# A change to a kernel

A Trainium2 kernel in raw Bass. Each change is traced through the code before it is run; then its result is given, and at the end why.

## The inputs

From the reference program:

~~~python
kernel_name = 'mk_rec_standalone_d1_rec_r8_9eeb9f'
~~~

The reference program's inputs, by name, type and shape:

~~~text
r_dx: float32 [512, 13]
r_sx: int32 [512, 26]
L0_rec_emb_table: float32 [26, 12500, 64]
L0_rec_att_w_W: float32 [64, 64]
L0_rec_att_w_b: float32 [64]
L0_rec_att_d_W: float32 [64, 1]
L0_rec_att_d_b: float32 [1]
L0_rec_bn_gamma: float32 [77]
L0_rec_bn_beta: float32 [77]
L0_rec_w1: float32 [77, 256]
L0_rec_b1: float32 [256]
L0_rec_w2: float32 [256, 128]
L0_rec_b2: float32 [128]
L0_rec_w3: float32 [128, 64]
L0_rec_b3: float32 [64]
L0_rec_wf: float32 [64, 1]
L0_rec_bf: float32 [1]
~~~

## The kernel

This version passes the check below. Parts that the changes do not touch are left out, as marked.

~~~python
import concourse.bass as bass
from concourse import mybir
from contextlib import ExitStack
F32 = mybir.dt.float32
I32 = mybir.dt.int32
ALU = mybir.AluOpType
ACT = mybir.ActivationFunctionType
AX = mybir.AxisListType
B, F, V, D, A, ND = 512, 26, 12500, 64, 64, 13
# ... lines 10 to 35 stand in the diff
        def sb(name, shape, dt=F32):
            return ctx.enter_context(nc.sbuf_tensor(name, shape, dt))
        def ps(name, shape):
            return ctx.enter_context(nc.psum_tensor(name, shape, F32))
        def sem(name):
            return ctx.enter_context(nc.semaphore(name))
        ident = sb("ident", [128, 128])
        att_w2 = sb("att_w2", [128, A])
        att_bias = sb("att_bias", [128, 1])
        att_d_slide = sb("att_d_slide", [128, 2 * (K - 1) + Q])
        score_bias = sb("score_bias", [128, 1])
        w1_sb = sb("w1_sb", [FEA, H1])
        w2_sb = sb("w2_sb", [128, H1 // 128, H2])
        w3_sb = sb("w3_sb", [H2, H3])
        wf_sb = sb("wf_sb", [H3, 1])
        b1_sb = sb("b1_sb", [128, H1 // 128])
        b2_sb = sb("b2_sb", [H2, 1])
        b3_sb = sb("b3_sb", [H3, 1])
        bf_sb = sb("bf_sb", [1, 1])
# ... lines 55 to 69 stand in the diff
        neg_max = sb("neg_max", [128, 2])
        expd = sb("expd", [128, NPAIR])
# ... lines 72 to 82 stand in the diff
        h1 = sb("h1", [128, H1 // 128, B])
        h2 = sb("h2", [H2, B])
        h3 = sb("h3", [H3, B])
        prob = sb("prob", [1, B])
        z_ps = ps("z_ps", [128, 4, 512])
        s_ps = ps("s_ps", [128, 512])
        g_ps = ps("g_ps", [128, 512])
        tr_ps = [ps(f"tr_ps{i}", [128, 512]) for i in range(2)]
        l2_ps, l3_ps = (g_ps, tr_ps[0]), (tr_ps[1], s_ps)
        sx_loaded = sem("sx_loaded")
        consts_made = sem("consts_made")
        zeros_made = sem("zeros_made")
        att_loaded = sem("att_loaded")
        dense_loaded = sem("dense_loaded")
# ... lines 97 to 103 stand in the diff
        z_ready = sem("z_ready")
        hid_ready = sem("hid_ready")
        scored = sem("scored")
        max_step = sem("max_step")
        exp_done = sem("exp_done")
        inv_done = sem("inv_done")
        skew_done = sem("skew_done")
# ... lines 111 to 117 stand in the diff
        dx_turned = sem("dx_turned")
        dx_ready = sem("dx_ready")
        feat_ready = sem("feat_ready")
        stats_done = sem("stats_done")
# ... lines 122 to 124 left out
        feat_n_ready = [sem(f"feat_n_ready{h}") for h in range(H)]
        l1_done = [sem(f"l1_done{h}") for h in range(H)]
        h1_ready = [[sem(f"h1_ready{h}{m}") for m in range(H1 // 128)] for h in range(H)]
        l2_done = [sem(f"l2_done{h}") for h in range(H)]
        h2_ready = [sem(f"h2_ready{h}") for h in range(H)]
        l3_done = [sem(f"l3_done{h}") for h in range(H)]
        h3_ready = [sem(f"h3_ready{h}") for h in range(H)]
# ... lines 132 to 168 stand in the diff
                sp.dma_start(att_bias[p:p + D, :], att_wb.rearrange("(a n) -> a n", n=1)).then_inc(att_loaded, 16)
            sp.wait_ge(zeros_made, 1)
            for h in range(H):
                p = h * D
                sp.dma_start(att_d_slide[p:p + D, 2 * (K - 1) + h:2 * (K - 1) + h + 1],
                             att_d).then_inc(att_loaded, 16)
            sp.dma_start(score_bias[:, :], att_db.partition_broadcast(128)).then_inc(att_loaded, 16)
            sp.dma_start(w1_sb[:, :], w1).then_inc(dense_loaded, 16)
            sp.dma_start(w2_sb[:, :, :], w2.rearrange("(m p) n -> p m n", p=128)).then_inc(dense_loaded, 16)
            sp.dma_start(w3_sb[:, :], w3).then_inc(dense_loaded, 16)
            sp.dma_start(wf_sb[:, :], wf).then_inc(dense_loaded, 16)
            for m in range(H1 // 128):
                sp.dma_start(b1_sb[:, m:m + 1],
                             b1[m * 128:(m + 1) * 128].rearrange("(p n) -> p n", n=1)).then_inc(dense_loaded, 16)
            sp.dma_start(b2_sb[:, :], b2.rearrange("(p n) -> p n", n=1)).then_inc(dense_loaded, 16)
            sp.dma_start(b3_sb[:, :], b3.rearrange("(p n) -> p n", n=1)).then_inc(dense_loaded, 16)
            sp.dma_start(bf_sb[:, :], bf.rearrange("(p n) -> p n", n=1)).then_inc(dense_loaded, 16)
# ... lines 186 to 236 stand in the diff
                    pe.wait_ge(prod_ready, (u + 1) * 2)
                if n >= 2:
                    pe.wait_ge(hid_ready, n - 1)
                cols = prod[:, u % PROD_RING, :, :].rearrange("p (k c) n -> p k (c n)", k=2)
                for h in range(H):
                    rows = slice(h * D, (h + 1) * D)
                    for kk in range(2):
# ... lines 244 to 277 stand in the diff
                        m = 4 * (n // 2 - lo) + 2 * h + n % 2
                        mm = nc.tensor.matmul(g_bank(q)[D * h:D * (h + 1), j * C * F:(j + 1) * C * F],
                                              emb[:, n, h, :],
# ... lines 281 to 328 stand in the diff
                for m in range(H1 // 128):
                    nc.tensor.matmul(z_ps[:, 2 * h + m, 0:BH], w1_sb[:, m * 128:(m + 1) * 128],
                                     feat_n[:, h * BH:(h + 1) * BH], start=True, stop=True).then_inc(l1_done[h], 1)
            for h in range(H):
                for m in range(H1 // 128):
                    pe.wait_ge(h1_ready[h][m], 1)
                    mm = nc.tensor.matmul(l2_ps[h][:, 0:BH], w2_sb[:, m, :], h1[:, m, h * BH:(h + 1) * BH],
                                          start=(m == 0), stop=(m == H1 // 128 - 1))
                mm.then_inc(l2_done[h], 1)
            for h in range(H):
                pe.wait_ge(h2_ready[h], 1)
                nc.tensor.matmul(l3_ps[h][0:H3, 0:BH], w3_sb[:, :], h2[:, h * BH:(h + 1) * BH],
                                 start=True, stop=True).then_inc(l3_done[h], 1)
            for h in range(H):
                pe.wait_ge(h3_ready[h], 1)
                nc.tensor.matmul(z_ps[0:1, h, 0:BH], wf_sb[:, :], h3[:, h * BH:(h + 1) * BH],
                                 start=True, stop=True).then_inc(logit_done[h], 1)
        @block.scalar
        def _(act):
            def spread(v):
# ... lines 349 to 356 stand in the diff
                    act.wait_ge(scored, u - (HID_RING - 1))
                act.wait_ge(z_ready, n + 1)
                nc.scalar.activation(hid[:, u % HID_RING, :, lo:lo + width],
                                     z_ps[:, 2 * (n % 2):2 * (n % 2) + 2, 0:width], ACT.Relu,
                                     bias=att_bias[:, :], scale=1.0).then_inc(hid_ready, 1)
            def exponentials(b):
                act.wait_ge(max_step, (b + 1) * 2)
                if b > 0:
# ... lines 365 to 390 stand in the diff
            def relu_bias(dst, src, bias, ready):
                nc.scalar.activation(dst, src, ACT.Relu, bias=bias, scale=1.0).then_inc(ready, 1)
            for h in range(H):
                act.wait_ge(l1_done[h], 1)
                relu_bias(h1[:, 0, h * BH:(h + 1) * BH], z_ps[:, 2 * h, 0:BH], b1_sb[:, 0:1], h1_ready[h][0])
            act.wait_ge(l2_done[1], 1)
            relu_bias(h2[:, BH:B], l2_ps[1][:, 0:BH], b2_sb[:, :], h2_ready[1])
            act.wait_ge(l3_done[1], 1)
# ... lines 399 to 428 stand in the diff
                if v >= PROD_RING:
                    dve.wait_ge(z_ready, (v - PROD_RING + 1) * NR)
                t = tr_ps[v % 2][:, :]
                left = bass.AP(t.tensor, t.offset, [list(t.ap)[0], [Q, X], [0, NDELTA], [1, F]])
                e = emb_t[:, v, :, :]
                right = bass.AP(e.tensor, e.offset + 1, [list(e.ap)[0], [FW, X], [1, NDELTA], [1, F]])
                slot = prod[:, v % PROD_RING, :, :]
                nc.vector.tensor_tensor(slot[:, :, 0:NFULL].rearrange("p x (s i) -> p x s i", i=F), left, right,
                                        ALU.mult).then_inc(prod_ready, 1)
                nc.vector.tensor_tensor(slot[:, :, NFULL:NPAIR],
                                        t[:, 0:X * Q].rearrange("p (x j) -> p x j", j=Q)[:, :, 0:F // 2],
                                        e[:, :, F // 2:F], ALU.mult).then_inc(prod_ready, 1)
            def maxima(b):
                dve.wait_ge(scored, BLOCKS[b][1])
                nc.vector.tensor_reduce(neg_max[:, 0:1], s_ps[:, 0:NPAIR], AX.X, ALU.max, negate=True).then_inc(max_step, 1)
                dve.wait_ge(max_step, b * 2 + 1)
                nc.vector.scalar_tensor_tensor(out=neg_max[:, 1:2], in0=neg_max[:, 0:1], scalar=score_bias[:, :],
                                               in1=score_bias[:, :], op0=ALU.subtract, op1=ALU.add).then_inc(max_step, 1)
            def weights(b):
                dve.wait_ge(exp_done, b + 1)
                nc.vector.reciprocal(denom[:, 1:2], denom[:, 0:1]).then_inc(inv_done, 1)
                dve.wait_ge(inv_done, b + 1)
                if b > 0:
                    dve.wait_ge(compact_ready, b)
                base = att_skew[:, :, :]
                part = list(base.ap)[0]
                full = bass.AP(base.tensor, base.offset + 1, [part, [1, NDELTA], [FW + 1, F]])
                half = bass.AP(base.tensor, base.offset + F // 2, [part, [FW + 1, F // 2]])
                nc.vector.tensor_scalar(full, expd[:, 0:NFULL].rearrange("p (s i) -> p s i", i=F),
# ... lines 458 to 467 stand in the diff
            def pooling(q):
# ... lines 469 to 486 stand in the diff
                dve.wait_ge(feat_ready, (t + 1) * H)
                for h in range(H):
# ... lines 489 to 526 stand in the diff
            nc.vector.reciprocal(bn_tmp[:, 1:2], bn_tmp[:, 0:1]).then_inc(bn_step, 1)
            dve.wait_ge(bn_step, 2)
            nc.vector.tensor_tensor(bn_tmp[:, 2:3], bn_tmp[:, 1:2], gamma_sb[:, :], ALU.mult).then_inc(bn_step, 1)
            nc.vector.tensor_scalar(bn_tmp[:, 3:4], bn_mv[:, 0:1], -1.0, None, ALU.mult).then_inc(neg_mean, 1)
            dve.wait_ge(neg_mean, 1)
            dve.wait_ge(bn_step, 3)
            nc.vector.scalar_tensor_tensor(out=bn_tmp[:, 4:5], in0=bn_tmp[:, 2:3], scalar=bn_tmp[:, 3:4],
                                           in1=beta_sb[:, :], op0=ALU.mult, op1=ALU.add).then_inc(bn_step, 1)
            dve.wait_ge(bn_step, 4)
            for h in range(H):
                nc.vector.tensor_scalar(feat_n[:, h * BH:(h + 1) * BH], feat[:, h * BH:(h + 1) * BH], bn_tmp[:, 2:3],
                                        bn_tmp[:, 4:5], ALU.mult, ALU.add).then_inc(feat_n_ready[h], 1)
            def relu_bias(dst, src, bias, ready):
                nc.vector.tensor_scalar(dst, src, bias, 0.0, ALU.add, ALU.max).then_inc(ready, 1)
            for h in range(H):
                dve.wait_ge(l1_done[h], 2)
                relu_bias(h1[:, 1, h * BH:(h + 1) * BH], z_ps[:, 2 * h + 1, 0:BH], b1_sb[:, 1:2], h1_ready[h][1])
            dve.wait_ge(l2_done[0], 1)
            relu_bias(h2[:, 0:BH], l2_ps[0][:, 0:BH], b2_sb[:, :], h2_ready[0])
            dve.wait_ge(l3_done[0], 1)
            relu_bias(h3[:, 0:BH], l3_ps[0][0:H3, 0:BH], b3_sb[:, :], h3_ready[0])
# ... lines 548 to 550 left out
def kernel(**inputs):
# ... lines 552 to 556 left out
    for name in _INS:
        a = np.ascontiguousarray(inputs[name])
        arrays[f"in_{name}"] = a
        args.append(nc.dram_tensor(f"in_{name}", a.shape, mybir.dt.from_np(a.dtype), kind="ExternalInput").ap())
    args.append(nc.dram_tensor("out_prob", (B,), F32, kind="ExternalOutput").ap())
# ... lines 562 to 564 left out
~~~

## The check

Each version is built for the chip and then run in the instruction-level simulator with its race detector on. The run must end, and the outputs must be finite and agree with the reference within bounds. A version can fail by a data race, a semaphore race, a deadlock, NaN or inf, wrong values, a read of memory that it has not written, or a refusal by the build. The simulator fills memory that was never written with NaN and refuses most reads of bytes that still belong to an earlier tile.

## Change 1, to the kernel above

~~~diff
--- before.py
+++ after.py
@@ -10,26 +10,43 @@
 H1, H2, H3 = 256, 128, 64
 FEA = D + ND
 EPS = 1e-5
-H, C, K, T = 2, 4, 16, 4
+H, C, K = 2, 4, 16
 BH = B // H
 Q = 32
 NDELTA = F // 2 - 1
 NFULL = NDELTA * F
 NPAIR = F * (F - 1) // 2
 FW = F + NDELTA
-NU = T * K // 2
+NS = 2
+KM = 26
+SPARE = Q - F
+EXTRA = KM * SPARE // F
+UM, UE = KM // 2, EXTRA // 2
+NU = NS * (UM + UE)
 X = 2 * C
 CS = NPAIR + 1
 UC = C * CS
 ROUNDS = ((0, 436), (436, 436), (872, 432))
 NR = len(ROUNDS)
 PROD_RING, HID_RING = 3, 2
-BLOCKS = ((0, 8), (8, 16), (16, 24), (24, 28), (28, 32))
+NG = NS * H * KM
+N_EXTRA = NS * H * C * EXTRA
+EXTRA_AT = (7, 13, 19, 25, 29, 31)
+MAIN_AT = tuple(v for v in range(NU) if v not in EXTRA_AT)
+NEEDS = tuple(s * UM + ((x + 1) * 2 * F - 1) // (2 * SPARE) for s in range(NS) for x in range(UE))
+BLOCKS = ((0, 6), (6, 12), (12, 18), (18, 24), (24, 28), (28, 32))
 LAST = len(BLOCKS) - 1
+NPOS = NU // 2
 NQ = NU // 2
-BATCH = 2 * 2 * C
-FIRST_ROWS = 32
-assert T * K * H * C == B and C * Q == 128 and H * D == 128 and NFULL + F // 2 == NPAIR
+BATCH = 2 * X
+GROUP_A = 224
+assert NU * X * H == B and C * Q == 128 and H * D == 128 and NFULL + F // 2 == NPAIR
+assert EXTRA * F == KM * SPARE and N_EXTRA + NG * C == B
+def column(v):
+    if v in EXTRA_AT:
+        n = EXTRA_AT.index(v)
+        return X * n if n < 4 else GROUP_A + 16 + X * (n - 4)
+    return 4 * X + X * MAIN_AT.index(v)
 def afm_kernel(nc, dx, sx, table, att_w, att_wb, att_d, att_db, gamma, beta,
                w1, b1, w2, b2, w3, b3, wf, bf, out):
     with ExitStack() as ctx:
@@ -55,15 +72,18 @@
         gamma_sb = sb("gamma_sb", [FEA, 1])
         beta_sb = sb("beta_sb", [FEA, 1])
         eps_sb = sb("eps_sb", [FEA, 1])
-        dx_rows = sb("dx_rows", [128, T, FEA])
-        sx_raw = sb("sx_raw", [128, C, F], I32)
-        field_base = sb("field_base", [128, F], I32)
-        sx_wrap = sb("sx_wrap", [128, C, F])
-        sx_pos = sb("sx_pos", [128, C, F])
-        sx_clip = sb("sx_clip", [128, C, F])
-        rows_f = sb("rows_f", [128, C, Q])
-        rows_all = sb("rows_all", [128, 128], I32)
-        emb = sb("emb", [128, T * K, H, D])
+        dx_rows = sb("dx_rows", [128, 2 * H, FEA])
+        sx_raw = sb("sx_raw", [NG, C, Q], I32)
+        field_flat = sb("field_flat", [1, EXTRA, F], I32)
+        field_base = sb("field_base", [128, Q], I32)
+        sx_wrap = sb("sx_wrap", [NG, C, Q])
+        sx_pos = sb("sx_pos", [NG, C, Q])
+        sx_clip = sb("sx_clip", [NG, C, Q])
+        rows_f = sb("rows_f", [NG, C, Q])
+        rows_all = sb("rows_all", [128, NG], I32)
+        emb = sb("emb", [128, 2 * NU, H, D])
+        extra_t = sb("extra_t", [128, NS, C, KM * SPARE])
+        extra_stage = sb("extra_stage", [128, 2, C, Q])
         emb_t = sb("emb_t", [128, NU, X, FW])
         prod = sb("prod", [128, PROD_RING, X, CS])
         hid = sb("hid", [128, HID_RING, H, UC])
@@ -72,11 +92,12 @@
         denom = sb("denom", [128, 2])
         att_skew = sb("att_skew", [128, F, FW])
         att_compact = sb("att_compact", [128, Q, F])
+        att_last = sb("att_last", [128, F, Q])
         att_diag = sb("att_diag", [128, 2, Q, C, F])
-        pooled_i = sb("pooled_i", [128, 2, BATCH, F])
+        pooled_i = sb("pooled_i", [128, 2 * BATCH, F])
         pooled = sb("pooled", [128, BH])
         feat = sb("feat", [FEA, B])
-        bn_raw = sb("bn_raw", [FEA, T * H, 6])
+        bn_raw = sb("bn_raw", [FEA, 2 * H, 6])
         bn_mv = sb("bn_mv", [FEA, 2])
         bn_tmp = sb("bn_tmp", [FEA, 5])
         feat_n = sb("feat_n", [FEA, B])
@@ -97,7 +118,13 @@
         rows_step = sem("rows_step")
         rows_turned = sem("rows_turned")
         rows_ready = sem("rows_ready")
-        gathered = [sem(f"gathered{u}") for u in range(NU)]
+        base_made = sem("base_made")
+        base_loaded = sem("base_loaded")
+        gathered = [sem(f"gathered{m}") for m in range(NS * UM)]
+        extra_ready = sem("extra_ready")
+        staged = sem("staged")
+        unturned = sem("unturned")
+        rows_back = sem("rows_back")
         turned = sem("turned")
         emb_t_ready = sem("emb_t_ready")
         prod_ready = sem("prod_ready")
@@ -111,7 +138,6 @@
         fold_done = sem("fold_done")
         diag_ready = sem("diag_ready")
         compact_ready = sem("compact_ready")
-        spread_ready = sem("spread_ready")
         g_ready = sem("g_ready")
         g_used = sem("g_used")
         pooled_done = sem("pooled_done")
@@ -132,37 +158,47 @@
         logit_done = [sem(f"logit_done{h}") for h in range(H)]
         prob_ready = sem("prob_ready")
         stored = sem("stored")
-        WARM_GATHER, WARM_SOFTMAX, WARM_NORM = 12, 16, 18
-        N_ATT, N_DENSE = 16 * 7, 16 * 13
-        DX_AT = 2
-        TURN_AT = {1: (0, 1), 2: (1, 1), 30: (29, 1), 31: (30, 1)}
-        for v in range(3, 30):
-            TURN_AT[v] = (v - 1, 0)
-        def turns_at(u, place):
-            return [v for v in range(1, NU) if TURN_AT[v] == (u, place)]
-        def block_of(u):
-            return next(b for b, (lo, hi) in enumerate(BLOCKS) if lo <= u < hi)
-        def block_ended(u):
-            return next((b for b, (_, hi) in enumerate(BLOCKS) if hi == u), None)
-        POOL_AT = {}
-        for b in range(LAST):
-            lo, hi = BLOCKS[b]
-            for i, q in enumerate(range(lo // 2, hi // 2)):
-                POOL_AT.setdefault(hi + 4 + i if b < LAST - 1 else NU, []).append(q)
-        LAST_Q = BLOCKS[LAST][0] // 2
-        OWN_Q = BLOCKS[LAST - 1][0] // 2
-        G_BANK = {OWN_Q: tr_ps[0][:, :], OWN_Q + 1: tr_ps[1][:, :], LAST_Q: z_ps[:, 0, :], LAST_Q + 1: z_ps[:, 1, :]}
-        WARM_BANK = z_ps[:, 3, :]
+        WARM_GATHER, WARM_SOFTMAX, WARM_NORM = 12, 12, 18
+        N_ATT, N_DENSE = 16 * 7, 16 * (11 + 6 * H)
+        TURN_AT = {1: (0, "T"), 2: (0, "P"), 3: (0, "E"), 4: (1, "P"), 5: (1, "E"), 6: (2, "P"), 7: (2, "E")}
+        for v in range(8, NU):
+            TURN_AT[v] = (v // 2 - 1, "P" if v in EXTRA_AT else "T")
+        TURN_AT[NU - 1] = (NPOS - 2, "E")
+        UNTURN_AT = {v: (v // 2 - 1, "T") for v in EXTRA_AT}
+        UNTURN_AT[EXTRA_AT[0]], UNTURN_AT[NU - 1] = (2, "P"), (NPOS - 2, "P")
+        STAGE_AT = {v: (v // 2 - 2, "E") for v in EXTRA_AT}
+        STAGE_AT[NU - 1] = (NPOS - 2, "T")
+        DX_PAIR = 2
+        POOL_AT = {(6, "P"): [0], (7, "P"): [1], (8, "P"): [2], (9, "P"): [3], (10, "P"): [4], (11, "P"): [5],
+                   (12, "P"): [6], (13, "T"): [7], (13, "P"): [8], (14, "P"): [9], (15, "T"): [10], (15, "P"): [11]}
+        OWN_Q, LAST_Q = BLOCKS[LAST - 1][0] // 2, BLOCKS[LAST][0] // 2
+        G_BANK = {10: tr_ps[0][:, :], 12: tr_ps[1][:, :], 13: g_ps[:, :]}
+        WARM_BANK = tr_ps[0][:, :]
+        def at(table, p, place):
+            return [v for v in sorted(table) if table[v] == (p, place)]
+        def block_of(v):
+            return next(b for b, (lo, hi) in enumerate(BLOCKS) if lo <= v < hi)
+        def block_ended(p):
+            return next((b for b, (_, hi) in enumerate(BLOCKS) if hi == 2 * p), None)
         def g_bank(q):
             return G_BANK.get(q, g_ps[:, :])
-        def diag_piece(copy, b, c, half, ready):
-            part = 2 * (BLOCKS[b][1] - BLOCKS[b][0])
-            quad, m = slice(Q * c, Q * (c + 1)), slice(half * part, (half + 1) * part)
-            copy(att_diag[quad, b % 2, m, c, :], att_compact[quad, m, :]).then_inc(ready, 1)
+        def diag_piece(copy, b, c, ready):
+            quad, m = slice(Q * c, Q * c + F), 4 * (BLOCKS[b][1] - BLOCKS[b][0])
+            copy(att_diag[quad, b % 2, 0:m, c, :], att_compact[quad, 0:m, :]).then_inc(ready, 16)
+        def extra_sx(i):
+            rows = sx[i * C * EXTRA:(i + 1) * C * EXTRA, :].rearrange("(c e) f -> c (e f)", c=C)
+            return rows.rearrange("c (k q) -> k c q", q=SPARE)
         block = ctx.enter_context(nc.Block())
         @block.sync
         def _(sp):
-            sp.dma_start(sx_raw[:, :, :], sx.rearrange("(g c) f -> g c f", c=C)).then_inc(sx_loaded, 16)
+            sp.dma_start(sx_raw[:, :, 0:F], sx[N_EXTRA:B, :].rearrange("(g c) f -> g c f", c=C)).then_inc(sx_loaded, 16)
+            for i in range(2):
+                sp.dma_start(sx_raw[i * KM:(i + 1) * KM, :, F:Q], extra_sx(i)).then_inc(sx_loaded, 16)
+            sp.wait_ge(base_made, 1)
+            for i in range(NS * H):
+                sp.dma_start(field_base[i * KM:(i + 1) * KM, F:Q],
+                             field_flat[:, :, :].rearrange("a e f -> a (e f)").rearrange("a (k q) -> a k q", q=SPARE)
+                             ).then_inc(base_loaded, 16)
             for h in range(H):
                 p = h * D
                 sp.dma_start(att_w2[p:p + D, :], att_w).then_inc(att_loaded, 16)
@@ -186,51 +222,76 @@
             sp.dma_start(gamma_sb[:, :], gamma.rearrange("(p n) -> p n", n=1)).then_inc(dense_loaded, 16)
             sp.dma_start(beta_sb[:, :], beta.rearrange("(p n) -> p n", n=1)).then_inc(dense_loaded, 16)
             sp.wait_ge(zeros_made, 2)
-            for hh in range(2):
-                sp.dma_start(dx_rows[:, 2 * hh:2 * hh + 2, D:FEA],
-                             dx.rearrange("(t p) n -> p t n", p=128)[:, 2 * hh:2 * hh + 2, :]).then_inc(dense_loaded, 16)
-            for b in range(LAST):
+            for h in range(H):
+                for i, lo, hi in ((0, 0, 24), (1, 24, 32), (1, 240, 256)):
+                    first = 0 if lo != 240 else 2
+                    rows = dx[(i * H + h) * C * EXTRA:(i * H + h + 1) * C * EXTRA, :].rearrange("(c e) n -> e c n", c=C)
+                    sp.dma_start(dx_rows[lo % 128:lo % 128 + hi - lo, 2 * h + lo // 128, D:FEA],
+                                 rows[first:first + (hi - lo) // C, :, :]).then_inc(dense_loaded, 16)
+                for i, lo, hi in ((0, 32, 128), (0, 128, 136), (1, 136, 240)):
+                    row = N_EXTRA + (i * H + h) * KM * C + lo - (32, 136)[i]
+                    sp.dma_start(dx_rows[lo % 128:lo % 128 + hi - lo, 2 * h + lo // 128, D:FEA],
+                                 dx[row:row + hi - lo, :]).then_inc(dense_loaded, 16)
+            for b in range(LAST - 1):
                 sp.wait_ge(compact_ready, b + 1)
                 if b == 0:
-                    sp.wait_ge(zeros_made, 5)
+                    sp.wait_ge(zeros_made, 6)
                 elif b > 1:
                     sp.wait_ge(g_ready, BLOCKS[b - 1][0] // 2)
-                used = 4 * (BLOCKS[b][1] - BLOCKS[b][0])
                 for c in range(C):
-                    quad = slice(Q * c, Q * (c + 1))
-                    sp.dma_start(att_diag[quad, b % 2, 0:used, c, :], att_compact[quad, 0:used, :]).then_inc(diag_ready, 16)
+                    diag_piece(sp.dma_start, b, c, diag_ready)
             sp.wait_ge(prob_ready, H)
-            sp.dma_start(out.rearrange("(a n) -> a n", a=1), prob[:, :]).then_inc(stored, 16)
-            sp.wait_ge(stored, 16)
+            p2 = prob[:, :].rearrange("a (h n) -> a h n", h=H)
+            main = out[N_EXTRA:B].rearrange("(a s h n) -> a s h n", a=1, s=NS, h=H)
+            for i, lo in ((0, 32), (1, 136)):
+                sp.dma_start(main[:, i], p2[:, :, lo:lo + KM * C]).then_inc(stored, 16)
+            extra = out[0:N_EXTRA].rearrange("(a s h c e) -> a s h e c", a=1, s=NS, h=H, c=C)
+            for h in range(H):
+                for i, first, lo, hi in ((0, 0, 0, 24), (1, 0, 24, 32), (1, 2, 240, 256)):
+                    sp.dma_start(extra[:, i, h, first:first + (hi - lo) // C, :],
+                                 p2[:, h, lo:hi].rearrange("a (e c) -> a e c", c=C)).then_inc(stored, 16)
+            sp.wait_ge(stored, 16 * (NS + 3 * H))
         @block.gpsimd
         def _(pool):
-            nc.gpsimd.iota(field_base[:, :], pattern=[[V, F]], base=0, channel_multiplier=0).then_inc(consts_made, 1)
+            nc.gpsimd.iota(field_flat[:, :, :], pattern=[[0, EXTRA], [V, F]], base=0, channel_multiplier=0).then_inc(base_made, 1)
+            nc.gpsimd.iota(field_base[:, 0:F], pattern=[[V, F]], base=0, channel_multiplier=0).then_inc(consts_made, 1)
             nc.gpsimd.memset(ident[:, :], 0.0).then_inc(consts_made, 1)
             nc.gpsimd.memset(eps_sb[:, :], EPS).then_inc(consts_made, 1)
             pool.wait_ge(consts_made, 3)
             nc.gpsimd.affine_select(out=ident[:, :], in_=ident[:, :], compare_op=ALU.not_equal, fill=1.0,
                                     base=0, pattern=[[-1, 128]], channel_multiplier=1).then_inc(consts_made, 1)
-            for n in range(T * K):
-                for h in range(H):
-                    g = n * H + h
-                    if g == 0:
-                        pool.wait_ge(rows_ready, 1)
-                    elif g == FIRST_ROWS:
-                        pool.wait_ge(rows_ready, 2)
-                    nc.gpsimd.indirect_dma_start(
-                        emb[:, n, h, :], None, table.rearrange("f v d -> (f v) d"),
-                        bass.IndirectOffsetOnAxis(ap=rows_all[:, g:g + 1], axis=0),
-                    ).then_inc(gathered[n // 2], 16)
+            for m, v in enumerate(MAIN_AT):
+                for kk in range(2):
+                    for h in range(H):
+                        g = (m // UM * H + h) * KM + 2 * (m % UM) + kk
+                        if (m, kk, h) == (0, 0, 0):
+                            pool.wait_ge(rows_ready, 1)
+                        elif (m, kk, h) == (UM, 0, 0):
+                            pool.wait_ge(rows_ready, 2)
+                        nc.gpsimd.indirect_dma_start(
+                            emb[:, 2 * v + kk, h, :], None, table.rearrange("f v d -> (f v) d"),
+                            bass.IndirectOffsetOnAxis(ap=rows_all[:, g:g + 1], axis=0),
+                        ).then_inc(gathered[m], 16)
         @block.tensor
         def _(pe):
             def turn(v):
-                pe.wait_ge(gathered[v], 2 * H * 16)
+                if v in EXTRA_AT:
+                    pe.wait_ge(rows_back, EXTRA_AT.index(v) + 1)
+                else:
+                    pe.wait_ge(gathered[MAIN_AT.index(v)], 2 * H * 16)
                 if v >= 2:
                     pe.wait_ge(prod_ready, (v - 1) * 2)
                 for kk in range(2):
                     last = nc.tensor.transpose(tr_ps[v % 2][:, kk * 128:(kk + 1) * 128],
                                                emb[:, 2 * v + kk, :, :].rearrange("p h d -> p (h d)"), ident[:, :])
                 last.then_inc(turned, 1)
+            def unturn(v):
+                pe.wait_ge(staged, EXTRA_AT.index(v) + 1)
+                pe.wait_ge(prod_ready, (v - 1) * 2)
+                for kk in range(2):
+                    last = nc.tensor.transpose(tr_ps[v % 2][:, kk * 128:(kk + 1) * 128],
+                                               extra_stage[:, kk, :, :].rearrange("p c j -> p (c j)"), ident[:, :])
+                last.then_inc(unturned, 1)
             def hidden(u, r):
                 n, (lo, width) = u * NR + r, ROUNDS[r]
                 if r == 0:
@@ -244,34 +305,32 @@
                         mm = nc.tensor.matmul(z_ps[kk * A:(kk + 1) * A, 2 * (n % 2) + h, 0:width], att_w2[rows, :],
                                               cols[rows, kk, lo:lo + width], start=True, stop=True)
                 mm.then_inc(z_ready, 1)
-            def scores(u, h):
+            def scores(u):
                 b = block_of(u)
                 lo, hi = BLOCKS[b]
-                if h == 0:
-                    pe.wait_ge(hid_ready, (u + 1) * NR)
-                    if u == lo and b > 0:
-                        pe.wait_ge(exp_done, b)
-                w = 2 * (u - lo) + h
-                for c in range(C):
-                    mm = nc.tensor.matmul(s_ps[Q * c:Q * (c + 1), 0:NPAIR],
-                                          att_d_slide[:, 2 * (K - 1 - w):2 * (K - 1 - w) + Q],
-                                          hid[:, u % HID_RING, h, c * CS:c * CS + NPAIR],
-                                          start=(u == lo and h == 0), stop=(u == hi - 1 and h == 1))
-                if h == 1:
-                    mm.then_inc(scored, 1)
+                pe.wait_ge(hid_ready, (u + 1) * NR)
+                if u == lo and b > 0:
+                    pe.wait_ge(exp_done, b)
+                for h in range(H):
+                    w = 2 * (u - lo) + h
+                    for c in range(C):
+                        mm = nc.tensor.matmul(s_ps[Q * c:Q * (c + 1), 0:NPAIR],
+                                              att_d_slide[:, 2 * (K - 1 - w):2 * (K - 1 - w) + Q],
+                                              hid[:, u % HID_RING, h, c * CS:c * CS + NPAIR],
+                                              start=(u == lo and h == 0), stop=(u == hi - 1 and h == 1))
+                mm.then_inc(scored, 1)
             def pool_batch(q):
                 b = block_of(2 * q)
                 lo = BLOCKS[b][0]
-                if b == LAST:
-                    pe.wait_ge(spread_ready, 2 * C)
-                else:
-                    pe.wait_ge(diag_ready, (b + 1) * 16 * C)
+                pe.wait_ge(diag_ready, (b + 1) * 16 * C)
                 if q == 0:
                     pe.wait_ge(dx_ready, 1)
-                elif q < OWN_Q:
-                    pe.wait_ge(g_used, q)
-                elif q < LAST_Q:
+                elif q == 10:
+                    pe.wait_ge(prod_ready, (NU - 1) * 2)
+                elif q == 12:
                     pe.wait_ge(prod_ready, NU * 2)
+                else:
+                    pe.wait_ge(g_used, {11: 10, 13: 12}.get(q, q))
                 for j in range(4):
                     n = 4 * q + j
                     for h in range(H):
@@ -281,48 +340,64 @@
                                               att_diag[:, b % 2, m, :, :].rearrange("p c i -> p (c i)"),
                                               start=True, stop=True)
                 mm.then_inc(g_ready, 1)
+            def pool_last():
+                lo, hi = BLOCKS[LAST]
+                pe.wait_ge(compact_ready, LAST + 1)
+                for n in range(2 * lo, 2 * hi):
+                    for h in range(H):
+                        m = 4 * (n // 2 - lo) + 2 * h + n % 2
+                        for c in range(C):
+                            j = (n - 2 * lo) * F
+                            mm = nc.tensor.matmul(z_ps[D * h:D * (h + 1), c, j:j + F], emb[Q * c:Q * c + F, n, h, :],
+                                                  att_last[Q * c:Q * c + F, :, m], start=True, stop=True)
+                mm.then_inc(g_ready, 1)
             def turn_dx():
                 pe.wait_ge(dense_loaded, N_DENSE)
-                for t in range(T):
+                for t in range(2 * H):
                     mm = nc.tensor.transpose(g_ps[0:FEA, t * 128:(t + 1) * 128], dx_rows[:, t, :], ident[:, :])
                 mm.then_inc(dx_turned, 1)
             def keep_warm(n, bank):
                 for _ in range(n):
                     nc.tensor.matmul(bank[:, 0:128], ident[:, :], ident[:, :], start=True, stop=True)
+            def at_place(p, place):
+                for v in at(TURN_AT, p, place):
+                    if UNTURN_AT.get(v) == (p, place):
+                        unturn(v)
+                    turn(v)
+                for v in at(UNTURN_AT, p, place):
+                    if TURN_AT[v] != (p, place):
+                        unturn(v)
+                for q in POOL_AT.get((p, place), ()):
+                    pool_batch(q)
             pe.wait_ge(consts_made, 4)
-            pe.wait_ge(rows_step, 5)
-            nc.tensor.transpose(tr_ps[1][:, 0:128], rows_f[:, :, :].rearrange("p c j -> p (c j)"),
-                                ident[:, :]).then_inc(rows_turned, 1)
+            pe.wait_ge(rows_step, 4)
+            nc.tensor.transpose(tr_ps[1][:, 0:NG], rows_f[:, :, :].rearrange("p c j -> p (c j)"),
+                                ident[0:NG, 0:NG]).then_inc(rows_turned, 1)
             keep_warm(WARM_GATHER, z_ps[:, 0, :])
             pe.wait_ge(rows_ready, 2)
             turn(0)
             pe.wait_ge(att_loaded, N_ATT)
-            for u in range(NU):
-                late = u > 0 and block_ended(u) is None and u - 1 in [lo for lo, _ in BLOCKS]
-                for v in turns_at(u, 0):
-                    turn(v)
+            for p in range(NPOS):
+                u = 2 * p
                 hidden(u, 0)
-                for v in turns_at(u, 1):
-                    turn(v)
-                if u > 0 and not late:
-                    scores(u - 1, 0)
                 hidden(u, 1)
                 if u > 0:
-                    scores(u - 1, 0 if late else 1)
+                    scores(u - 1)
+                at_place(p, "T")
                 hidden(u, 2)
-                if late:
-                    scores(u - 1, 1)
-                if u == DX_AT:
+                hidden(u + 1, 0)
+                at_place(p, "P")
+                if p == DX_PAIR:
                     turn_dx()
-                for q in POOL_AT.get(u, ()):
-                    pool_batch(q)
-            scores(NU - 1, 0)
-            scores(NU - 1, 1)
-            for q in POOL_AT[NU]:
+                hidden(u + 1, 1)
+                hidden(u + 1, 2)
+                scores(u)
+                at_place(p, "E")
+            scores(NU - 1)
+            for q in range(OWN_Q, LAST_Q):
                 pool_batch(q)
             keep_warm(WARM_SOFTMAX, WARM_BANK)
-            for q in range(LAST_Q, NQ):
-                pool_batch(q)
+            pool_last()
             keep_warm(WARM_NORM, WARM_BANK)
             for h in range(H):
                 pe.wait_ge(feat_n_ready[h], 1)
@@ -349,8 +424,25 @@
                 act.wait_ge(turned, v + 1)
                 src = tr_ps[v % 2][:, 0:X * Q].rearrange("p (x j) -> p x j", j=Q)
                 dst = emb_t[:, v, :, :]
-                nc.scalar.copy(dst[:, :, 0:Q], src).then_inc(emb_t_ready, 1)
-                nc.scalar.copy(dst[:, :, Q:FW], src[:, :, Q - F:FW - F]).then_inc(emb_t_ready, 1)
+                nc.scalar.copy(dst[:, :, 0:F], src[:, :, 0:F]).then_inc(emb_t_ready, 1)
+                nc.scalar.copy(dst[:, :, F:FW], src[:, :, 0:FW - F]).then_inc(emb_t_ready, 1)
+            def spread_extra(v):
+                s, k = divmod(2 * MAIN_AT.index(v), KM)
+                src = tr_ps[v % 2][:, 0:X * Q].rearrange("p (k c j) -> p k c j", c=C, j=Q)[:, :, :, F:Q]
+                dst = extra_t[:, s, :, k * SPARE:(k + 2) * SPARE].rearrange("p c (k q) -> p k c q", q=SPARE)
+                nc.scalar.copy(dst, src).then_inc(extra_ready, 1)
+            def stage(v):
+                n = EXTRA_AT.index(v)
+                act.wait_ge(extra_ready, NEEDS[n] + 1)
+                if n > 0:
+                    act.wait_ge(unturned, n)
+                s, x = divmod(n, UE)
+                src = extra_t[:, s, :, 2 * x * F:2 * (x + 1) * F].rearrange("p c (k j) -> p k c j", j=F)
+                nc.scalar.copy(extra_stage[:, :, :, 0:F], src).then_inc(staged, 1)
+            def rows_again(v):
+                act.wait_ge(unturned, EXTRA_AT.index(v) + 1)
+                nc.scalar.copy(emb[:, 2 * v:2 * v + 2, :, :].rearrange("p k h d -> p (k h d)"),
+                               tr_ps[v % 2][:, 0:2 * 128]).then_inc(rows_back, 1)
             def relu(u, r):
                 n, (lo, width) = u * NR + r, ROUNDS[r]
                 if r == 0 and u >= HID_RING:
@@ -365,26 +457,39 @@
                     act.wait_ge(skew_done, b * 2)
                 nc.scalar.activation(expd[:, :], s_ps[:, 0:NPAIR], ACT.Exp, bias=neg_max[:, 1:2], scale=1.0,
                                      accum_out=denom[:, 0:1]).then_inc(exp_done, 1)
+            def at_place(p, place):
+                for v in at(TURN_AT, p, place):
+                    spread(v)
+                    if v not in EXTRA_AT:
+                        spread_extra(v)
+                for v in at(UNTURN_AT, p, place):
+                    rows_again(v)
+                for v in at(STAGE_AT, p, place):
+                    stage(v)
+            for i in range(2, NS * H):
+                act.dma_start(sx_raw[i * KM:(i + 1) * KM, :, F:Q], extra_sx(i)).then_inc(sx_loaded, 16)
             nc.scalar.preload_act_table(ACT.Exp)
+            act.wait_ge(zeros_made, 5)
             spread(0)
+            spread_extra(0)
             act.wait_ge(att_loaded, N_ATT)
-            for u in range(NU):
-                ended = block_ended(u - 1)
-                for v in turns_at(u, 0):
-                    spread(v)
+            for p in range(NPOS):
+                u = 2 * p
                 relu(u, 0)
-                for v in turns_at(u, 1):
-                    spread(v)
-                if ended is not None:
-                    exponentials(ended)
                 relu(u, 1)
+                at_place(p, "T")
+                if block_ended(p) is not None:
+                    exponentials(block_ended(p))
                 relu(u, 2)
+                relu(u + 1, 0)
+                at_place(p, "P")
+                relu(u + 1, 1)
+                relu(u + 1, 2)
+                at_place(p, "E")
+            act.wait_ge(compact_ready, LAST)
+            for c in range(C // 2):
+                diag_piece(nc.scalar.copy, LAST - 1, c, diag_ready)
             exponentials(LAST)
-            act.wait_ge(compact_ready, LAST + 1)
-            act.wait_ge(g_ready, OWN_Q)
-            for c in range(C // 2):
-                for half in range(2):
-                    diag_piece(nc.scalar.copy, LAST, c, half, spread_ready)
             act.wait_ge(bn_step, 1)
             nc.scalar.activation(bn_tmp[:, 0:1], bn_mv[:, 1:2], ACT.Sqrt, bias=eps_sb[:, :], scale=1.0).then_inc(std_done, 1)
             nc.scalar.preload_act_table(ACT.Sigmoid)
@@ -399,30 +504,29 @@
             relu_bias(h3[:, BH:B], l3_ps[1][0:H3, 0:BH], b3_sb[:, :], h3_ready[1])
             for h in range(H):
                 act.wait_ge(logit_done[h], 1)
-                nc.scalar.activation(prob[:, :].rearrange("a (n h c) -> a h n c", h=H, c=C)[:, h],
-                                     z_ps[0:1, h, 0:BH].rearrange("a (n c) -> a n c", c=C), ACT.Sigmoid,
+                nc.scalar.activation(prob[:, h * BH:(h + 1) * BH], z_ps[0:1, h, 0:BH], ACT.Sigmoid,
                                      bias=bf_sb[:, :], scale=1.0).then_inc(prob_ready, 1)
         @block.vector
         def _(dve):
             for tile in (att_d_slide[:, :], dx_rows[:, :, 0:D], att_skew[:, :, :]):
                 nc.vector.memset(tile, 0.0).then_inc(zeros_made, 1)
-            dve.wait_ge(sx_loaded, 16)
-            dve.wait_ge(consts_made, 1)
+            dve.wait_ge(sx_loaded, 16 * (1 + NS * H))
             nc.vector.tensor_scalar(sx_wrap[:, :, :], sx_raw[:, :, :], 0.0, float(V), ALU.is_lt, ALU.mult).then_inc(rows_step, 1)
             dve.wait_ge(rows_step, 1)
             nc.vector.tensor_tensor(sx_pos[:, :, :], sx_raw[:, :, :], sx_wrap[:, :, :], ALU.add).then_inc(rows_step, 1)
             dve.wait_ge(rows_step, 2)
             nc.vector.tensor_scalar(sx_clip[:, :, :], sx_pos[:, :, :], 0.0, float(V - 1), ALU.max, ALU.min).then_inc(rows_step, 1)
             dve.wait_ge(rows_step, 3)
-            base = field_base[:, :].rearrange("p (a f) -> p a f", a=1)
-            nc.vector.tensor_tensor(rows_f[:, :, 0:F], sx_clip[:, :, :], base.broadcast_to([128, C, F]),
+            dve.wait_ge(consts_made, 1)
+            dve.wait_ge(base_loaded, 16 * NS * H)
+            base = field_base[0:NG, :].rearrange("p (a j) -> p a j", a=1)
+            nc.vector.tensor_tensor(rows_f[:, :, :], sx_clip[:, :, :], base.broadcast_to([NG, C, Q]),
                                     ALU.add).then_inc(rows_step, 1)
-            nc.vector.tensor_tensor(rows_f[:, :, F:Q], sx_clip[:, :, 0:Q - F],
-                                    base[:, :, 0:Q - F].broadcast_to([128, C, Q - F]), ALU.add).then_inc(rows_step, 1)
             dve.wait_ge(rows_turned, 1)
-            nc.vector.tensor_copy(rows_all[:, 0:FIRST_ROWS], tr_ps[1][:, 0:FIRST_ROWS]).then_inc(rows_ready, 1)
-            nc.vector.tensor_copy(rows_all[:, FIRST_ROWS:128], tr_ps[1][:, FIRST_ROWS:128]).then_inc(rows_ready, 1)
+            nc.vector.tensor_copy(rows_all[:, 0:H * KM], tr_ps[1][:, 0:H * KM]).then_inc(rows_ready, 1)
+            nc.vector.tensor_copy(rows_all[:, H * KM:NG], tr_ps[1][:, H * KM:NG]).then_inc(rows_ready, 1)
             nc.vector.memset(prod[:, :, :, NPAIR:CS], 0.0).then_inc(zeros_made, 1)
+            nc.vector.memset(extra_stage[:, :, :, F:Q], 0.0).then_inc(zeros_made, 1)
             nc.vector.memset(att_diag[:, :, :, :, :], 0.0).then_inc(zeros_made, 1)
             def products(v):
                 dve.wait_ge(emb_t_ready, (v + 1) * 2)
@@ -458,10 +562,13 @@
                                         denom[:, 1:2], None, ALU.mult).then_inc(skew_done, 1)
                 nc.vector.tensor_scalar(half, expd[:, NFULL:NPAIR], denom[:, 1:2], None, ALU.mult).then_inc(skew_done, 1)
                 dve.wait_ge(skew_done, (b + 1) * 2)
-                lo = Q - NDELTA
-                nc.vector.tensor_copy(att_skew[:, lo:F, Q - F:FW - F], att_skew[:, lo:F, Q:FW]).then_inc(fold_done, 1)
+                lo = F - NDELTA
+                nc.vector.tensor_copy(att_skew[:, lo:F, 0:FW - F], att_skew[:, lo:F, F:FW]).then_inc(fold_done, 1)
             def compact(b):
                 dve.wait_ge(fold_done, b + 1)
+                if b == LAST:
+                    nc.vector.transpose(att_last[:, :, :], att_skew[:, :, 0:Q]).then_inc(compact_ready, 1)
+                    return
                 if b > 0:
                     dve.wait_ge(diag_ready, b * 16 * C)
                 nc.vector.transpose(att_compact[:, :, :].rearrange("p m i -> p i m"), att_skew[:, :, 0:Q]).then_inc(compact_ready, 1)
@@ -469,18 +576,33 @@
                 dve.wait_ge(g_ready, q + 1)
                 if q >= 2:
                     dve.wait_ge(pooled_done, q - 1)
+                half = pooled_i[:, q % 2 * BATCH:(q % 2 + 1) * BATCH, :]
                 e = emb_t[:, 2 * q:2 * q + 2, :, 0:F].rearrange("p u x j -> p (u x) j")
-                nc.vector.tensor_tensor(pooled_i[:, q % 2, :, :],
-                                        g_bank(q)[:, 0:BATCH * F].rearrange("p (x i) -> p x i", i=F), e,
+                nc.vector.tensor_tensor(half, g_bank(q)[:, 0:BATCH * F].rearrange("p (x i) -> p x i", i=F), e,
                                         ALU.mult).then_inc(g_used, 1)
                 dve.wait_ge(g_used, q + 1)
-                nc.vector.tensor_reduce(pooled[:, q * BATCH:(q + 1) * BATCH], pooled_i[:, q % 2, :, :],
+                first, step = column(2 * q), column(2 * q + 1) - column(2 * q)
+                base = pooled[:, first:first + 1]
+                dst = bass.AP(base.tensor, base.offset, [list(base.ap)[0], [step, 2], [1, X]])
+                nc.vector.tensor_reduce(dst, half.rearrange("p (u x) i -> p u x i", x=X), AX.X, ALU.add).then_inc(pooled_done, 1)
+            def pooling_last():
+                lo, hi = BLOCKS[LAST]
+                dve.wait_ge(g_ready, LAST_Q + 1)
+                dve.wait_ge(pooled_done, LAST_Q)
+                nk = 2 * (hi - lo)
+                e = emb_t[:, lo:hi, :, 0:F].rearrange("p u (k c) j -> p (u k) c j", c=C)
+                g = z_ps[:, :, 0:nk * F].rearrange("p c (n i) -> p n c i", i=F)
+                nc.vector.tensor_tensor(pooled_i[:, :, :].rearrange("p (n c) i -> p n c i", c=C), g, e, ALU.mult).then_inc(g_used, 1)
+                dve.wait_ge(g_used, LAST_Q + 1)
+                base = pooled[:, GROUP_A:GROUP_A + 1]
+                dst = bass.AP(base.tensor, base.offset, [list(base.ap)[0], [X, 2], [2 * X, 2], [1, X]])
+                nc.vector.tensor_reduce(dst, pooled_i[:, :, :].rearrange("p (t w x) i -> p t w x i", t=2, x=X),
                                         AX.X, ALU.add).then_inc(pooled_done, 1)
             feat_h = feat[:, :].rearrange("p (h n) -> p h n", h=H)
-            GROUP = BH // T
+            GROUPS = ((0, GROUP_A), (GROUP_A, BH))
             def statistics(t):
-                dve.wait_ge(pooled_done, (t + 1) * NQ // T)
-                cols = slice(t * GROUP, (t + 1) * GROUP)
+                dve.wait_ge(pooled_done, LAST_Q + t)
+                cols = slice(*GROUPS[t])
                 for h in range(H):
                     nc.vector.tensor_copy(feat_h[0:D, h, cols], pooled[h * D:(h + 1) * D, cols]).then_inc(feat_ready, 1)
                 dve.wait_ge(dx_ready, 1)
@@ -489,38 +611,37 @@
                     nc.vector.bn_stats(bn_raw[:, t * H + h, :], feat_h[:, h, cols]).then_inc(stats_done, 1)
             dve.wait_ge(zeros_made, 4)
             products(0)
-            for u in range(NU):
-                for q in POOL_AT.get(u - 1, ()):
+            for p in range(NPOS):
+                for q in POOL_AT.get((p - 1, "P"), ()):
+                    if q != 9:
+                        pooling(q)
+                if block_ended(p) is not None:
+                    maxima(block_ended(p))
+                if block_ended(p - 1) is not None:
+                    weights(block_ended(p - 1))
+                    compact(block_ended(p - 1))
+                for q in POOL_AT.get((p, "T"), ()):
                     pooling(q)
-                    if q % (NQ // T) == NQ // T - 1:
-                        statistics(q // (NQ // T))
-                if u + 1 < NU:
-                    products(u + 1)
-                if u == DX_AT:
+                for v in [v for v in range(1, NU) if TURN_AT[v][0] == p]:
+                    if v == NU - 1:
+                        pooling(9)
+                    products(v)
+                if p == DX_PAIR:
                     dve.wait_ge(dx_turned, 1)
-                    nc.vector.tensor_copy(feat[D:FEA, :].rearrange("p (h n c) -> p h n c", h=H, c=C),
-                                          g_ps[D:FEA, :].rearrange("p (n h c) -> p h n c", h=H, c=C)).then_inc(dx_ready, 1)
-                if block_ended(u) is not None:
-                    maxima(block_ended(u))
-                if block_ended(u - 1) is not None:
-                    weights(block_ended(u - 1))
-                    compact(block_ended(u - 1))
-            for q in POOL_AT[NU - 1] + POOL_AT[NU]:
-                pooling(q)
-                if q % (NQ // T) == NQ // T - 1:
-                    statistics(q // (NQ // T))
+                    nc.vector.tensor_copy(feat[D:FEA, :], g_ps[D:FEA, :]).then_inc(dx_ready, 1)
+            for c in range(C // 2, C):
+                dve.wait_ge(compact_ready, LAST)
+                diag_piece(nc.vector.tensor_copy, LAST - 1, c, diag_ready)
+            pooling(11)
             maxima(LAST)
+            pooling(OWN_Q)
             weights(LAST)
             compact(LAST)
-            dve.wait_ge(compact_ready, LAST + 1)
-            dve.wait_ge(g_ready, OWN_Q)
-            for c in range(C // 2, C):
-                for half in range(2):
-                    diag_piece(nc.vector.tensor_copy, LAST, c, half, spread_ready)
-            for q in range(LAST_Q, NQ):
-                pooling(q)
-            statistics(T - 1)
-            dve.wait_ge(stats_done, T * H)
+            pooling(OWN_Q + 1)
+            statistics(0)
+            pooling_last()
+            statistics(1)
+            dve.wait_ge(stats_done, 2 * H)
             nc.vector.bn_aggr(bn_mv[:, :], bn_raw[:, :, :].rearrange("p t s -> p (t s)")).then_inc(bn_step, 1)
             dve.wait_ge(std_done, 1)
             dve.wait_ge(dense_loaded, N_DENSE)
~~~

### Trace

1. Hunks in order.
 - Constants: T goes; NS=2, KM=26, EXTRA=6, UM=13, UE=3, NU=32, NG=104, N_EXTRA=96; six BLOCKS; `column(v)`.
 - Buffers: `sx_raw`, `sx_wrap`, `sx_pos`, `sx_clip` and `rows_f` become [104,4,32]; `field_flat`, `extra_t`, `extra_stage`, `att_last` are new; `pooled_i` flat; `bn_raw` 4 groups.
 - Semaphores: `base_made`, `base_loaded`, `extra_ready`, `staged`, `unturned`, `rows_back` added; `spread_ready` removed.
 - Schedule tables TURN_AT, UNTURN_AT, STAGE_AT, POOL_AT; `diag_piece` increments by 16.
 - SP: index, dx, diagonal and output DMAs. Pool: second iota, gathers of 26 units.
 - PE: `unturn`, `pool_last`, paired loop. ACT: `spread_extra`, `stage`, `rows_again`. DVE: index arithmetic, fold, `compact`, pooling, statistics, main loop.

2. Index layout. g=(s*2+h)*26+k. `sx_raw[:, :, 0:F]` takes samples 96+4g+c; `extra_sx(i)` puts flat (e f) index 6k+q of sample 24i+6c+e in columns 26..31. `field_flat` has pattern [0,6],[V,26], so the same flat index gives f*V. DVE waits `sx_loaded` 16*5: one DMA plus two on SP plus two on ACT. `base_loaded` 64 is four DMAs, each behind `base_made`. All 104 rows by 32 columns are written before the add. The transpose uses `ident[0:NG, 0:NG]` for a 104-row input, giving 104 columns. Closed.

3. Gathers. m=0: g=0, 26, 1, 27, all below 52, after `rows_ready` 1; m=13 starts at g=52 after `rows_ready` 2. The copies cut at H*KM=52. Closed.

4. Do the extra samples come back correctly? `spread_extra(v)` writes k*6..(k+2)*6 of `extra_t[:, s, c]`. `stage` n reads flats 52x..52x+51. NEEDS is 4, 8, 12, 17, 21, 25. For n=0 (v=7, stage at (1,E)) v=0..5 are spread: `extra_ready` is 6, needed 5. For n=3 (v=25, at (10,E)) main index 17 is v=20, turned at (9,T). For n=5 (v=31, at (14,T)) index 25 is v=30, spread just before in the same place, and the count 26 is waited for. Columns 26..31 of `extra_stage` are zero: ACT waits `zeros_made` 5, the fifth memset. `unturn` waits `staged`, `rows_again` waits `unturned`, `turn` waits `rows_back`; the next `stage` waits `unturned` n. Closed.

5. Can `turn(v)` overwrite tr_ps[v%2] while ACT is still in `spread_extra(v-2)`? `prod_ready` (v-1)*2 proves only the two `spread` copies. v=2 at (0,P): PE has passed `hidden(1,0)`, n=3, `hid_ready` 2, so relu(0,1), which ACT issues after `spread_extra(0)`. v=3 at (0,E): `scores(0)` waits `hid_ready` 3, and relu(0,2) follows `spread_extra(1)`. v=10 at (4,T): `hidden(8,0)` waits `hid_ready` 23, past relu n=20, which follows `spread_extra(8)`. The Trainium skill calls ScalarE's queue strict FIFO, so those later completions cover the read. For `unturn`, `staged` follows the earlier spreads. Closed by the hid_ready waits.

6. Deadlock over the pairs. p=0: turns 1 (T), 2 (P), 3 (E); `hidden(1,0)` needs products(1), available. p=13: DVE runs pooling(6), weights(3), compact(3), pooling(7), products 28, 29; PE at T does turn(28) on `prod_ready` 54, unturn(29) on 56, pool_batch(7) on `g_used` 7 from pooling(6). No cycle. p=14: pooling(8), maxima(4) on `scored` 28, issued by PE before T, products(30), pooling(9), products(31). PE at P: unturn(31) needs products(29), pool_batch(9) needs `g_used` 9. Then turn(31), and products(31) closes. p=15: compact(4), then pooling(10). Tail: pool_batch(12) needs `diag_ready` 320: four DMA blocks of 64 plus two ACT and two DVE pieces of 16, all after `compact_ready` 5. No cycle.

7. att_diag reuse. Block 4 uses half 0, read by q=6..8. Neither piece waits on `g_ready`, but DVE's pooling(8) waited `g_ready` 9 before compact(4), whose increment both engines wait for. compact(4) waits `diag_ready` 256, so no DMA still reads att_compact. Block 5 writes `att_last` instead. Closed.

8. PSUM banks. q=10 goes to tr_ps[0] after `prod_ready` 62 (products(30)); q=12 to tr_ps[1] after 64; q=11 and q=13 to g_ps after `g_used` 10 and 12. The warm matmuls in tr_ps[0] follow pool_batch(13), so pooling(10) has read it. `pool_last` writes z_ps after `scores(31)` waited `hid_ready` 96. Its row tile c writes bank c only, which meets the Trainium skill's rule on row tiles sharing a bank. Start partitions 0/32/64/96 are legal for its 26-row inputs.

9. Values. Fold: lo=14, columns 26..37 go to 0..11, matching `emb_t` columns F:FW now holding 0..11. Rows 26..31 of each quadrant hold other samples, but `diag_piece` writes only 26 rows over a memset att_diag, and `pool_last` slices 26 rows. Row 4(u-lo)+2h+kk of the scores equals m, at most 23.

10. Columns. v=0..27 has 24 mains: 32+192=224, plus four extras in 0..31: GROUP_A exactly. Last block: 28 at 224, 29 at 240, 30 at 232, 31 at 248; steps [8,2],[16,2] agree. dx: 24, 8 and 16 extra rows and 96+8 and 104 main rows per h fill 256; six DMAs per h give N_DENSE=16*23. The output DMAs invert it: 2+6 give `stored` 128. Statistics groups of 224 and 32 differ in size; six values per group leave space for counts, though the Trainium skill does not say how they are combined.

11. Legality. `pooling(3)` has step 8-... : v=6 at 80, v=7 at 0, step -80, staying inside `pooled`; the destination is an ordinary signed step. Dx sources are [e,c,n] against [(e c),n] with equal element counts. Compute increments of 16 match a sum wait. `tensor_reduce` over (t w x i) has four free dims. None is refused by a printed line.

12. Correction to step 11: the negative step belongs to pooling q=3 as v=6,7 is q=3, and likewise q=6, 9, 12 (12,13; 18,19; 24,25); all lie in 0..255. SBUF growth is about 10 KB on a total near 197 KB of 208 KiB usable: fits.

13. Weighing. No race, cycle or layout fault remains. The riskiest new access is `spread_extra` reading tr_ps without a semaphore of its own in `turn`, closed by `pe.wait_ge(hid_ready, n - 1)`. What remains is whether the builder takes the unusual patterns: mixed DMA shapes, negative steps and increments of 16. The forecast is a pass.

Verdict before the run: it passes the check (chance of passing: 71 in 100).

### Result

The version was refused by the build.

~~~text
ValueError: Your last dimension for out_prob ap.ap=[[1, 6], [6, 4]] isn't contiguous! This results in O(n) DMAs for 1 element each. Fix or silence with `dma_start(..., allow_slow_non_contiguous=True)` or `with nc.allow_non_contiguous_dma(reason=...)`, which add [1, 1] padding
  line 683, in kernel: afm_kernel(nc, *args)
  line 192, in afm_kernel: @block.sync
  line 251, in _: sp.dma_start(extra[:, i, h, first:first + (hi - lo) // C, :],
~~~

## Trying a fix

The message names the DRAM side of the extra store. `extra` splits `out[0:N_EXTRA]` as `(a s h c e)` and permutes it to `a s h e c`, so `e` steps 1 and `c` steps EXTRA = 6. The first piece, columns 0 to 24, has six `e` and four `c`: exactly `[[1, 6], [6, 4]]`, whose innermost dimension steps 6. Change 1 added this store. Permuting only the DMA to `c e` would give `prob` an innermost step of C = 4, the same slip on the SBUF side. A repair has to reorder the values before the DMA. The Sigmoid calls can do that, since they already move every logit and engine patterns may be strided. The printed `dx`, `sx` and `att_diag` transfers keep `n`, `f`, `q` or `i` innermost and contiguous.

~~~diff
--- before.py
+++ after.py
@@ -241,15 +241,7 @@
                 for c in range(C):
                     diag_piece(sp.dma_start, b, c, diag_ready)
-            sp.wait_ge(prob_ready, H)
-            p2 = prob[:, :].rearrange("a (h n) -> a h n", h=H)
-            main = out[N_EXTRA:B].rearrange("(a s h n) -> a s h n", a=1, s=NS, h=H)
-            for i, lo in ((0, 32), (1, 136)):
-                sp.dma_start(main[:, i], p2[:, :, lo:lo + KM * C]).then_inc(stored, 16)
-            extra = out[0:N_EXTRA].rearrange("(a s h c e) -> a s h e c", a=1, s=NS, h=H, c=C)
-            for h in range(H):
-                for i, first, lo, hi in ((0, 0, 0, 24), (1, 0, 24, 32), (1, 2, 240, 256)):
-                    sp.dma_start(extra[:, i, h, first:first + (hi - lo) // C, :],
-                                 p2[:, h, lo:hi].rearrange("a (e c) -> a e c", c=C)).then_inc(stored, 16)
-            sp.wait_ge(stored, 16 * (NS + 3 * H))
+            sp.wait_ge(prob_ready, 4 * H)
+            sp.dma_start(out.rearrange("(a n) -> a n", a=1), prob[:, :]).then_inc(stored, 16)
+            sp.wait_ge(stored, 16)
         @block.gpsimd
         def _(pool):
@@ -503,8 +495,14 @@
             act.wait_ge(l3_done[1], 1)
             relu_bias(h3[:, BH:B], l3_ps[1][0:H3, 0:BH], b3_sb[:, :], h3_ready[1])
+            main = prob[:, N_EXTRA:B].rearrange("a (s h n) -> a s h n", s=NS, h=H)
+            extra = prob[:, 0:N_EXTRA].rearrange("a (s h c e) -> a s h e c", s=NS, h=H, c=C)
             for h in range(H):
                 act.wait_ge(logit_done[h], 1)
-                nc.scalar.activation(prob[:, h * BH:(h + 1) * BH], z_ps[0:1, h, 0:BH], ACT.Sigmoid,
-                                     bias=bf_sb[:, :], scale=1.0).then_inc(prob_ready, 1)
+                nc.scalar.activation(main[:, :, h, :], z_ps[0:1, h, 32:240].rearrange("a (s n) -> a s n", s=NS),
+                                     ACT.Sigmoid, bias=bf_sb[:, :], scale=1.0).then_inc(prob_ready, 1)
+                for i, first, lo, hi in ((0, 0, 0, 24), (1, 0, 24, 32), (1, 2, 240, 256)):
+                    nc.scalar.activation(extra[:, i, h, first:first + (hi - lo) // C, :],
+                                         z_ps[0:1, h, lo:hi].rearrange("a (e c) -> a e c", c=C),
+                                         ACT.Sigmoid, bias=bf_sb[:, :], scale=1.0).then_inc(prob_ready, 1)
         @block.vector
         def _(dve):
~~~

`prob` now holds output order: 96 extra values, then two blocks of 2 * 104 main ones, 512 in all. Each `h` gives one main and three extra Sigmoid calls, so `prob_ready` reaches 8, and one contiguous DMA is stored and counted as 16. No buffer grows. The refusal came while the sync block was traced, so faults in the other engines' blocks may be hidden: increments of 16 on compute instructions and negative steps in `pooling` are the main risks. Chance of passing: 72 in 100.

The patched version failed with a data race.

~~~text
PsumBankConflict: PSUM bank conflict (core 0): DVE READ(tr_ps0) and the earlier Activation READ(tr_ps0) both use PSUM bank 6, partitions 0-31, and nothing orders them: the earlier instruction is Activation instruction #5 and engine DVE is only synchronized with Activation instructions through #4. Two engines may not access one 2048-byte PSUM bank within the same 32-partition quadrant at the same time, reads included and whether or not their bytes overlap (here partitions 0-127 on Activation and 0-127 on DVE): the bank is one single-ported RAM per partition and the hardware does not arbitrate. On trn2 the NEFF runs to completion and NRT reports TRAINIUM_NC_ERROR_TYPE_PSUM_COLLISION (NRT_EXEC_COMPLETED_WITH_ERR, code 1004), a colliding read can return corrupted data and a colliding Activation or DVE write is mostly dropped; measured for every pairing of a PE write, an Activation read or write and a DVE read or write in one block, clean across quadrants and across banks. Order the two with a semaphore wait, or put them on different banks. (neuron-cc's scheduler fences such pairs, in a p
~~~

### A second try, on top of the first

The first fault is gone: the build now accepts the store, and a fault it hid shows. The end of the message is cut. DVE is synchronized through Activation #4, while #5 also reads `tr_ps0`. At the start `spread(0)` issues two copies that raise `emb_t_ready`, then `spread_extra(0)` reads the same bank and raises only `extra_ready`. So #4 is very likely the second copy and #5 the extra read. `products(0)` waits for `emb_t_ready` 2 and reads the bank beside it. Change 1 added this third reader. Step 5 asked only about PE overwriting the bank. Every main unit has the slip; extra units have no such read. `products` must wait for `extra_ready`, one count per main unit; this also covers `pool_batch(10)` behind `prod_ready` 62.

~~~diff
--- before.py
+++ after.py
@@ -529,4 +529,6 @@
             def products(v):
                 dve.wait_ge(emb_t_ready, (v + 1) * 2)
+                if v not in EXTRA_AT:
+                    dve.wait_ge(extra_ready, MAIN_AT.index(v) + 1)
                 if v >= PROD_RING:
                     dve.wait_ge(z_ready, (v - PROD_RING + 1) * NR)
~~~

ACT issues `spread_extra` in ascending `MAIN_AT` order, directly behind the two copies and with no wait between, so count index + 1 means this unit's read is over and no new cycle arises. Later increments come from the same engine, in order. `rows_again` reads its bank before `turn` reuses it and before the matching `products`. The run stopped early, so most of the schedule is still unexercised; that is the remaining risk. Chance of passing: 72 in 100.

The patched version passed the check.

The pass confirms both tries together: contiguous store first, bank ordering second. The first try's sentence "A repair has to reorder the values before the DMA" is too strong: the message also offers `allow_slow_non_contiguous=True` or `nc.allow_non_contiguous_dma`, which would let the build accept this strided store with one-element transfers. `prob` in output order and `prob_ready` 8 passed the check; nothing was run on a chip. It cures both faults. It gives up the direct permuting store, adds six Sigmoid calls, and gives up the overlap of `products` with the same unit's `spread_extra`. The "main risks" of the first forecast, increments of 16 and negative steps, were not refused. No other printed place needs mending.

## Why change 1 failed

The rule that decides the build is in the message: in a raw Bass kernel like this one, a DMA operand whose last dimension is strided, here with step 6, is refused unless the code explicitly allows the slow form. The Trainium skill's DMA page gives the reason, one descriptor per element for a strided last dimension. Before the change, `out.rearrange("(a n) -> a n", a=1)` had step 1, because `prob` was already in output order.

The second fault has its own rule. Two engines may not access one PSUM bank in the same 32-partition quadrant at the same time, two reads included. The message of the second run says so, and so does the Trainium skill's PSUM page. Before the change ACT read each unit's turned values in `tr_ps` with two copies only, and both raised `emb_t_ready`. The wait for `(v + 1) * 2` therefore put every ACT read of unit v in front of the DVE reads. `spread_extra` is a read issued after the last counted increment, so that count says nothing of it.

On a chip. The build refuses this version, so no program exists and nothing reaches a chip.

The trace in hindsight. Step 11 is where the forecast missed the refusal: "None is refused by a printed line". It looked at the `[e,c,n]` sources, whose last dimension n is contiguous, and at signed steps, but never wrote out the strides of the output view. Step 10 touched the same lines and stopped at values: "The output DMAs invert it". That is right as a mapping, yet it says nothing of whether the operand is allowed. Step 13 named "mixed DMA shapes" as a remaining risk without testing one.

The bank conflict needed a different question at step 5. Its `hid_ready` waits order PE's writes after the reads of `spread_extra`, and they hold. They do not order DVE, which goes by `emb_t_ready`. Step 5 itself notes that the `prod_ready` count proves "only the two `spread` copies"; asking what that means for `products`, a reader of the same bank, gives the second fault. Step 8 listed banks for writes and reuse, and did not pair reads with reads, so "No race" in step 13 was too strong. Step 13 also calls the `spread_extra` read closed by `pe.wait_ge(hid_ready, n - 1)`, which is true against PE's writes only.

To carry over. When a change permutes a DRAM view inside a DMA, write the step and count of each dimension on both sides and see that the last one steps by 1, or that the slow form is allowed on purpose; a correct element mapping does not settle whether the builder accepts the pattern. When a change adds a reader of a PSUM bank, order it against the other engines' reads as well as their writes in the same 32-partition quadrants.
